# A change to a kernel

A Trainium2 kernel in Tile for eight cores. Each change is traced through the code before it is run; then its result is given, and at the end why.

## The inputs

From the reference program:

~~~python
kernel_name = 'mk_hybrid_d1_jaxref_r8_ac2b22'
~~~

The reference program's inputs, by name, type and shape, before any split over the cores:

~~~text
L0_attn_a_x: bfloat16 [4, 512, 128]
L0_attn_a_norm_weight: bfloat16 [128]
L0_attn_a_w_qkv: bfloat16 [384, 128]
L0_attn_a_temperature: bfloat16 [8, 1, 1]
L0_attn_a_w_out: bfloat16 [128, 128]
L0_attn_b_W_qkv: bfloat16 [128, 384]
L0_attn_b_b_qkv: bfloat16 [384]
L0_attn_b_W_proj: bfloat16 [128, 128]
L0_attn_b_b_proj: bfloat16 [128]
L0_ffn_router_w: bfloat16 [8, 128]
L0_ffn_actor_w1: bfloat16 [50, 128]
L0_ffn_actor_b1: bfloat16 [50]
L0_ffn_actor_w2: bfloat16 [6, 50]
L0_ffn_actor_b2: bfloat16 [6]
L0_ffn_gate_w: bfloat16 [8, 336, 128]
L0_ffn_up_w: bfloat16 [8, 336, 128]
L0_ffn_down_w: bfloat16 [8, 128, 336]
~~~

## The kernel

This version passes the check below. Lines that stand in the diff are not repeated here, as marked.

~~~python
import math
from concourse import bass, mybir
from concourse.masks import make_identity
from concourse.replica_groups import *
from concourse.libnrt import *
dt = mybir.dt
A = mybir.AluOpType
F = mybir.ActivationFunctionType
AX = mybir.AxisListType
BF, H16, F32 = dt.bfloat16, dt.float16, dt.float32
GRP = [list(range(8))]
NEG = -1e30
SC = 8 ** -0.5
T1, T2, T3, T4 = -math.log(9.0), -math.log(3.0), math.log(0.85 / 0.15), math.log(19.0)
GS = 2.0 ** -9
def input_shard_spec():
    c8 = ("core_a", "core_b", "hbm")
    return {
        "L0_attn_a_x": (("core_a", "core_b"), None, None),
        "L0_ffn_gate_w": (c8, None, None),
        "L0_ffn_up_w": (c8, None, None),
        "L0_ffn_down_w": (c8, None, None),
    }
def popc(m):
    return bin(m).count("1")
def kernel(tc, ins, outs):
    nc = tc.nc
    V, S, P, T = nc.vector, nc.scalar, nc.gpsimd, nc.tensor
    xin = ins["L0_attn_a_x"]
    out = outs[0]
    with tc.sbuf_pool(name="c", bufs=1) as c, tc.sbuf_pool(name="w", bufs=3) as w, \
            tc.psum_pool(name="pt", bufs=2) as pt, tc.psum_pool(name="pg", bufs=2) as pg, \
            tc.psum_pool(name="pu", bufs=2) as pu, tc.psum_pool(name="po", bufs=2) as po:
        pr = pt
# ... lines 35 to 81 stand in the diff
        V.memset(eps5[:], 1e-5)
        onesh = sb([128, 128], H16, "onesh")
# ... lines 84 to 99 stand in the diff
        for src, dst in ((gw, myg), (uw, myu)):
            ps = pt.tile([128, 336], BF, name="tp")
            for t in range(3):
                T.transpose(ps[:, t * 112:(t + 1) * 112], src[:, t, :], idb[:112, :112])
            S.copy(out=dst[:], in_=ps[:])
        ps = pt.tile([112, 3, 128], BF, name="tp")
        dw3 = dw[:].rearrange("h (p t) -> h t p", t=3)
        for t in range(3):
            T.transpose(ps[:, t, :], dw3[:, t, :], idb[:])
        S.copy(out=myd[:], in_=ps[:])
        allg = sb([128, 8, 336], BF, "allg")
        allu = sb([128, 8, 336], BF, "allu")
        alld = sb([112, 8, 384], BF, "alld")
        with tc.collective(replica_groups=GRP, shared_outs=[allg[:], allu[:], alld[:]], sems=3) as cc:
            i1 = cc.remote_dma_broadcast_einops(allg[:], myg[:], remote_sem=cc.sems[0], repeat="R p f -> S p R f")
            i2 = cc.remote_dma_broadcast_einops(allu[:], myu[:], remote_sem=cc.sems[1], repeat="R p f -> S p R f")
            i3 = cc.remote_dma_broadcast_einops(alld[:], myd[:].rearrange("p t h -> p (t h)"), remote_sem=cc.sems[2], repeat="R p f -> S p R f")
# ... lines 117 to 148 stand in the diff
        S.copy(out=woT[:], in_=ps[:])
        etmp = sb([128, 1], F32, "etmp")
        V.tensor_scalar(out=etmp[:], in0=tpb[:], scalar1=math.log(1.0 / GS), scalar2=None, op0=A.add)
        G = pg.tile([128, 128], F32, name="g")
        for t in range(4):
            T.matmul(G[:], lhsT=z[:, t, :], rhs=z[:, t, :], start=(t == 0), stop=(t == 3))
# ... lines 155 to 185 stand in the diff
        Bp = pu.tile([128, 128], F32, name="u")
# ... lines 187 to 217 stand in the diff
        wbT = sb([128, 3, 128], BF, "wbT")
        V.tensor_copy(out=wbT[:], in_=ps[:])
        ps = pg.tile([128, 2, 128], F32, name="g")
        T.matmul(ps[:, 0, :], lhsT=wbT[:, 0, :], rhs=wbT[:, 1, :], start=True, stop=True)
        T.matmul(ps[:, 1, :], lhsT=wbT[:, 2, :], rhs=wp[:], start=True, stop=True)
# ... lines 223 to 230 stand in the diff
        T.matmul(ps[:, 2:3], lhsT=bqb[:, 0, :], rhs=bq3[:, 1:2], start=True, stop=True)
        T.matmul(ps[:, 4:132], lhsT=bqb[:, 1, :], rhs=wp[:], start=True, stop=False)
        T.matmul(ps[:, 4:132], lhsT=onesb[0:1, :], rhs=bp[:], start=False, stop=True)
        ub = sb([128, 3], F32, "ub")
        V.tensor_copy(out=ub[:], in_=ps[:, 0:3])
        wqbk = sb([128, 1], H16, "wqbk")
        V.tensor_copy(out=wqbk[:], in_=ps[:, 1:2])
        bvp = sb([128, 128], F32, "bvp")
        V.tensor_copy(out=bvp[:], in_=ps[:, 4:132])
        idm = sb([128, 3, 128], BF, "idm")
        for i, cf in enumerate((2.0, 7.0, 5.0)):
# ... lines 242 to 315 stand in the diff
            ex = w.tile([128, 2, 8], F32, name="ex")
            V.scalar_tensor_tensor(out=ex[:], in0=dd[:], scalar=1.0, in1=den[:], op0=A.add, op1=A.mult)
# ... lines 318 to 366 stand in the diff
        V.tensor_copy(out=zb[:], in_=ps[:])
        with tc.collective(replica_groups=GRP, shared_outs=[zp[:]], sems=1, alternate_barrier_sems=True) as cc:
            for arm in tc.SwitchCoreId([mybir.EngineType.Pool], n=128):
                me = arm.logical % 8
                base = arm.logical - me
                tgt = logical_to_physical_core_id(base + (me ^ 1))
                pa = PhysicalAddress.from_phys(tgt, node_id=arm.pa.node_id)
# ... lines 374 to 415 stand in the diff
            S.activation(out=pe[:], in_=f[:], func=F.Exp, scale=0.1, bias=fm[:], accum_out=ss[:])
            V.reciprocal(out=ss[:], in_=ss[:])
            ps = pt.tile([128, 4, 128], H16, name="tp")
            for t in range(4):
                T.transpose(ps[:, t, :], pe[:, t * 128:(t + 1) * 128], idh[:])
            pT = w.tile([128, 4, 128], H16, name="pT")
            V.tensor_copy(out=pT[:], in_=ps[:])
            ac = po.tile([128, 128], F32, name="o")
            for t in range(4):
                T.matmul(ac[:], lhsT=pT[:, t, :], rhs=vv[:, t, :], start=(t == 0), stop=(t == 3))
            V.scalar_tensor_tensor(out=x3[:, j, :], in0=ac[:], scalar=ss[:], in1=x2b[:, j, :], op0=A.mult, op1=A.add)
        O = ffn(x3, 2)
        x4o = sb([128, 256], BF, "x4o")
        for j in range(2):
            V.tensor_tensor(out=x4o[:, j * 128:(j + 1) * 128], in0=x3[:, j, :], in1=O[j][:], op=A.add)
        allx = sb([128, 8, 256], BF, "allx")
        with tc.collective(replica_groups=GRP, shared_outs=[allx[:]], sems=1) as cc:
            i1 = cc.remote_dma_broadcast_einops(allx[:], x4o[:], remote_sem=cc.sems[0], repeat="R p f -> S p R f")
            cc.wait_inc(cc.sems[0], i1, acquire=[allx[:]])
        ov = out.rearrange("b (p f) c -> p b (f c)", f=4)
        nc.sync.dma_start(out=ov[:, 0:2], in_=allx[:].rearrange("p (b s) f -> p b (s f)", b=4)[:, 0:2])
        nc.scalar.dma_start(out=ov[:, 2:4], in_=allx[:].rearrange("p (b s) f -> p b (s f)", b=4)[:, 2:4])
~~~

## The check

Each version is built for the chip and then run in the instruction-level simulator with its race detector on. The run must end, and the outputs must be finite and agree with the reference within bounds. A version can fail by a data race, a semaphore race, a deadlock, NaN or inf, wrong values, a read of memory that it has not written, or a refusal by the build. The simulator fills memory that was never written with NaN and refuses most reads of bytes that still belong to an earlier tile. Tile gives a tile its slot at its first write; tiles of one tag take their slots in the order in which the code first writes them, while other ready work may be reordered; a deadlock over slots is found when the kernel is built.

## Change 1, to the kernel above

~~~diff
--- before.py
+++ after.py
@@ -35,47 +35,50 @@
         def sb(shape, d, name):
             return c.tile(shape, d, name=name)
         x4 = sb([128, 4, 128], BF, "x4")
-        nc.sync.dma_start(out=x4[:], in_=xin[0].rearrange("(p t) c -> p t c", t=4))
+        gw = sb([112, 3, 128], BF, "gw")
+        uw = sb([112, 3, 128], BF, "uw")
+        dw = sb([128, 336], BF, "dw")
         wqkv = sb([128, 3, 128], BF, "wqkv")
+        nwb = sb([128, 1], BF, "nwb")
+        tpb = sb([128, 1], BF, "tpb")
+        wo = sb([128, 128], BF, "wo")
+        w1 = sb([50, 128], BF, "w1")
+        rw = sb([8, 128], BF, "rw")
+        w2 = sb([6, 50], BF, "w2")
+        b1b = sb([128, 1], BF, "b1b")
+        b2b = sb([1, 6], BF, "b2b")
+        wb = sb([128, 3, 128], BF, "wb")
+        wp = sb([128, 128], BF, "wp")
+        bq3 = sb([128, 3], BF, "bq3")
+        bp = sb([1, 128], BF, "bp")
+        b1x = ins["L0_ffn_actor_b1"].rearrange("(p o) -> p o", o=1)
+        tp = ins["L0_attn_a_temperature"].rearrange("h a b -> h (a b)")
+        L = nc.sync.dma_start
+        L(out=x4[:], in_=xin[0].rearrange("(p t) c -> p t c", t=4))
+        nc.scalar.dma_start(out=gw[:], in_=ins["L0_ffn_gate_w"][0].rearrange("(p t) h -> p t h", t=3))
+        L(out=uw[:], in_=ins["L0_ffn_up_w"][0].rearrange("(p t) h -> p t h", t=3))
         nc.scalar.dma_start(out=wqkv[:], in_=ins["L0_attn_a_w_qkv"].rearrange("(k p) c -> p k c", k=3))
-        gw = sb([112, 3, 128], BF, "gw")
-        nc.sync.dma_start(out=gw[:], in_=ins["L0_ffn_gate_w"][0].rearrange("(p t) h -> p t h", t=3))
-        uw = sb([112, 3, 128], BF, "uw")
-        nc.scalar.dma_start(out=uw[:], in_=ins["L0_ffn_up_w"][0].rearrange("(p t) h -> p t h", t=3))
-        dw = sb([128, 336], BF, "dw")
-        nc.sync.dma_start(out=dw[:], in_=ins["L0_ffn_down_w"][0])
-        nwb = sb([128, 1], BF, "nwb")
-        nc.scalar.dma_start(out=nwb[:], in_=ins["L0_attn_a_norm_weight"].rearrange("(p o) -> p o", o=1))
-        tpb = sb([128, 1], BF, "tpb")
-        tp = ins["L0_attn_a_temperature"].rearrange("h a b -> h (a b)")
-        nc.sync.dma_start(out=tpb[:], in_=tp.unsqueeze(1).to_broadcast([8, 16, 1]))
-        wo = sb([128, 128], BF, "wo")
-        nc.scalar.dma_start(out=wo[:], in_=ins["L0_attn_a_w_out"][:, :])
-        w1 = sb([50, 128], BF, "w1")
-        nc.sync.dma_start(out=w1[:], in_=ins["L0_ffn_actor_w1"][:, :])
-        rw = sb([8, 128], BF, "rw")
-        nc.sync.dma_start(out=rw[:], in_=ins["L0_ffn_router_w"][:, :])
-        w2 = sb([6, 50], BF, "w2")
-        nc.sync.dma_start(out=w2[:], in_=ins["L0_ffn_actor_w2"][:, :])
-        b1b = sb([50, 1], BF, "b1b")
-        nc.sync.dma_start(out=b1b[:], in_=ins["L0_ffn_actor_b1"].rearrange("(p o) -> p o", o=1))
-        b2b = sb([1, 6], BF, "b2b")
-        nc.sync.dma_start(out=b2b[:], in_=ins["L0_ffn_actor_b2"].rearrange("(o p) -> o p", o=1))
-        wb = sb([128, 3, 128], BF, "wb")
-        nc.scalar.dma_start(out=wb[:], in_=ins["L0_attn_b_W_qkv"].rearrange("d (k e) -> d k e", k=3))
-        wp = sb([128, 128], BF, "wp")
-        nc.scalar.dma_start(out=wp[:], in_=ins["L0_attn_b_W_proj"][:, :])
-        bq3 = sb([128, 3], BF, "bq3")
-        nc.scalar.dma_start(out=bq3[:], in_=ins["L0_attn_b_b_qkv"].rearrange("(k p) -> p k", p=128))
-        bp = sb([1, 128], BF, "bp")
-        nc.scalar.dma_start(out=bp[:], in_=ins["L0_attn_b_b_proj"].rearrange("(o p) -> o p", o=1))
+        L(out=dw[:], in_=ins["L0_ffn_down_w"][0])
+        L(out=nwb[:], in_=ins["L0_attn_a_norm_weight"].rearrange("(p o) -> p o", o=1))
+        L(out=tpb[:], in_=tp.unsqueeze(1).to_broadcast([8, 16, 1]))
+        L(out=wo[:], in_=ins["L0_attn_a_w_out"][:, :])
+        L(out=w1[:], in_=ins["L0_ffn_actor_w1"][:, :])
+        L(out=rw[:], in_=ins["L0_ffn_router_w"][:, :])
+        V.memset(b1b[:], 8.0)
+        L(out=b1b[0:50], in_=b1x)
+        L(out=b1b[64:114], in_=b1x)
+        L(out=w2[:], in_=ins["L0_ffn_actor_w2"][:, :])
+        L(out=b2b[:], in_=ins["L0_ffn_actor_b2"].rearrange("(o p) -> o p", o=1))
+        L(out=wb[:], in_=ins["L0_attn_b_W_qkv"].rearrange("d (k e) -> d k e", k=3))
+        L(out=wp[:], in_=ins["L0_attn_b_W_proj"][:, :])
+        L(out=bq3[:], in_=ins["L0_attn_b_b_qkv"].rearrange("(k p) -> p k", p=128))
+        L(out=bp[:], in_=ins["L0_attn_b_b_proj"].rearrange("(o p) -> o p", o=1))
         hv = nc.vector.partition_id() % 2
+        S.preload_act_table_set("natural_log_exp_and_others")
         idb = sb([128, 128], BF, "idb")
         make_identity(nc, idb[:])
         idh = sb([128, 128], H16, "idh")
-        P.tensor_copy(out=idh[:], in_=idb[:])
-        idf = sb([128, 128], F32, "idf")
-        P.tensor_copy(out=idf[:], in_=idb[:])
+        make_identity(nc, idh[:])
         eps11 = sb([128, 1], F32, "eps11")
         V.memset(eps11[:], 1e-11)
         eps5 = sb([128, 1], F32, "eps5")
@@ -84,16 +87,34 @@
         V.memset(onesh[:], 1.0)
         onesb = sb([128, 128], BF, "onesb")
         V.memset(onesb[:], 1.0)
+        w1p = sb([64, 128], BF, "w1p")
+        V.memset(w1p[:], 0.0)
         mask = sb([128, 8, 16], F32, "mask")
         P.memset(mask[:], 0.0)
         P.affine_select(out=mask[:], in_=mask[:], compare_op=A.is_ge, fill=NEG, base=0,
                         pattern=[[-16, 8], [0, 16]], channel_multiplier=1)
         P.affine_select(out=mask[:], in_=mask[:], compare_op=A.is_ge, fill=NEG, base=15,
                         pattern=[[16, 8], [0, 16]], channel_multiplier=-1)
-        tri = sb([128, 8, 8], F32, "tri")
+        tri = sb([128, 2, 8, 8], F32, "tri")
         P.memset(tri[:], 0.0)
         for e in range(1, 8):
-            P.memset(tri[:, e, 0:e], 1.0)
+            P.memset(tri[:, :, e, 0:e], 1.0)
+        idf = sb([128, 128], F32, "idf")
+        P.tensor_copy(out=idf[:], in_=idb[:])
+        mv = sb([128, 4, 2], F32, "mv")
+        z = sb([128, 4, 128], H16, "z")
+        rs = sb([128, 4], F32, "rs")
+        st4 = sb([128, 4, 6], F32, "st4")
+        for t in range(4):
+            V.bn_stats(out=st4[:, t, :], in_=x4[:, t, :])
+        for t in range(4):
+            V.bn_aggr(out=mv[:, t, :], in_=st4[:, t, :])
+        lnv = sb([128, 4], F32, "lnv")
+        S.activation(out=lnv[:], in_=mv[:, :, 1], func=F.Ln, scale=1.0 + 1e-6, bias=eps11[:])
+        S.activation(out=rs[:], in_=lnv[:], func=F.Exp, scale=-0.5)
+        for t in range(4):
+            V.tensor_scalar(out=z[:, t, :], in0=x4[:, t, :], scalar1=mv[:, t, 0:1], scalar2=rs[:, t:t + 1],
+                            op0=A.subtract, op1=A.mult)
         myg = sb([128, 336], BF, "myg")
         myu = sb([128, 336], BF, "myu")
         myd = sb([112, 3, 128], BF, "myd")
@@ -117,32 +138,14 @@
             cc.wait_inc(cc.sems[0], i1, acquire=[allg[:]])
             cc.wait_inc(cc.sems[1], i2, acquire=[allu[:]])
             cc.wait_inc(cc.sems[2], i3, acquire=[alld[:]])
-        mv = sb([128, 4, 2], F32, "mv")
-        z = sb([128, 4, 128], H16, "z")
-        rs = sb([128, 4], F32, "rs")
-        for t in range(4):
-            st = w.tile([128, 6], F32, name="bst")
-            V.bn_stats(out=st[:], in_=x4[:, t, :])
-            V.bn_aggr(out=mv[:, t, :], in_=st[:])
-        lnv = sb([128, 4], F32, "lnv")
-        S.activation(out=lnv[:], in_=mv[:, :, 1], func=F.Ln, scale=1.0 + 1e-6, bias=eps11[:])
-        S.activation(out=rs[:], in_=lnv[:], func=F.Exp, scale=-0.5)
-        for t in range(4):
-            V.tensor_scalar(out=z[:, t, :], in0=x4[:, t, :], scalar1=mv[:, t, 0:1], scalar2=rs[:, t:t + 1],
-                            op0=A.subtract, op1=A.mult)
-        xo = sb([128, 2, 128], F32, "xo")
-        zo = sb([128, 2, 128], H16, "zo")
-        V.tensor_copy(out=zo[:], in_=z[:, bass.ds(hv * 2, 2), :])
-        V.tensor_copy(out=xo[:], in_=x4[:, bass.ds(hv * 2, 2), :])
         nw = sb([128, 1], F32, "nw")
         V.tensor_copy(out=nw[:], in_=nwb[:])
-        wqkT = sb([128, 256], H16, "wqkT")
-        ps = pt.tile([128, 256], BF, name="tp")
-        for k in range(2):
-            T.transpose(ps[:, k * 128:(k + 1) * 128], wqkv[:, k, :], idb[:])
-        V.tensor_scalar(out=wqkT[:], in0=ps[:], scalar1=nw[:], scalar2=None, op0=A.mult)
-        wv = sb([128, 128], H16, "wv")
-        P.tensor_copy(out=wv[:], in_=wqkv[:, 2, :])
+        wT = sb([128, 3, 128], H16, "wT")
+        ps = pt.tile([128, 3, 128], BF, name="tp")
+        for k in range(3):
+            T.transpose(ps[:, k, :], wqkv[:, k, :], idb[:])
+        V.tensor_scalar(out=wT[:], in0=ps[:], scalar1=nw[:], scalar2=None, op0=A.mult)
+        wqkT = wT[:, 0:2, :].rearrange("p k o -> p (k o)")
         woT = sb([128, 128], H16, "woT")
         ps = pt.tile([128, 128], BF, name="tp")
         T.transpose(ps[:], wo[:], idb[:])
@@ -155,31 +158,33 @@
         Gs = sb([128, 128], H16, "Gs")
         V.tensor_scalar(out=Gs[:], in0=G[:], scalar1=GS, scalar2=None, op0=A.mult)
         GW = pu.tile([128, 256], F32, name="u")
-        T.matmul(GW[:], lhsT=Gs[:], rhs=wqkT[:], start=True, stop=True)
+        T.matmul(GW[:], lhsT=Gs[:], rhs=wqkT, start=True, stop=True)
+        prod = sb([128, 256], H16, "prod")
+        V.tensor_tensor(out=prod[:], in0=GW[:], in1=wqkT, op=A.mult)
         gwk = sb([128, 128], H16, "gwk")
         S.copy(out=gwk[:], in_=GW[:, 128:256])
-        prod = sb([128, 256], H16, "prod")
-        V.tensor_tensor(out=prod[:], in0=GW[:], in1=wqkT[:], op=A.mult)
         NR = pr.tile([128, 130], F32, name="tp")
+        T.matmul(NR[:, 0:128], lhsT=onesh[:], rhs=prod[:, 128:256], start=True, stop=True)
         T.matmul(NR[:, 128:129], lhsT=prod[:, 0:128], rhs=onesh[:, 0:1], start=True, stop=True)
-        T.matmul(NR[:, 0:128], lhsT=onesh[:], rhs=prod[:, 128:256], start=True, stop=True)
         nrm = sb([128, 130], F32, "nrm")
         V.tensor_scalar(out=nrm[:, 0:129], in0=NR[:, 0:129], scalar1=1e-24 * GS, scalar2=None, op0=A.max)
         S.activation(out=nrm[:, 0:129], in_=nrm[:, 0:129], func=F.Ln, scale=1.0 / GS)
         rk = sb([128, 128], F32, "rk")
         rq = sb([128, 1], F32, "rq")
+        S.activation(out=rk[:], in_=nrm[:, 0:128], func=F.Exp, scale=-0.5)
         S.activation(out=rq[:], in_=nrm[:, 128:129], func=F.Exp, scale=-0.5, bias=etmp[:])
-        S.activation(out=rk[:], in_=nrm[:, 0:128], func=F.Exp, scale=-0.5)
         SS = pg.tile([128, 128], F32, name="g")
-        T.matmul(SS[:], lhsT=wqkT[:, 0:128], rhs=gwk[:], start=True, stop=True)
+        T.matmul(SS[:], lhsT=wT[:, 0, :], rhs=gwk[:], start=True, stop=True)
         lg = sb([128, 128], F32, "lg")
-        V.scalar_tensor_tensor(out=lg[:], in0=SS[:], scalar=rq[:], in1=rk[:], op0=A.mult, op1=A.mult)
+        V.tensor_tensor(out=lg[:], in0=SS[:], in1=rk[:], op=A.mult)
         mx = sb([128, 1], F32, "mx")
-        V.tensor_tensor(out=lg[:], in0=lg[:], in1=mask[:].rearrange("p a b -> p (a b)"), op=A.add)
-        V.reduce_max(out=mx[:], in_=lg[:], axis=AX.X, negate=True)
+        V.tensor_tensor_reduce(out=lg[:], in0=lg[:], in1=mask[:].rearrange("p a b -> p (a b)"), scale=1.0,
+                               scalar=-3e38, op0=A.add, op1=A.max, accum_out=mx[:])
+        nmx = sb([128, 1], F32, "nmx")
+        V.tensor_scalar(out=nmx[:], in0=mx[:], scalar1=rq[:], scalar2=-1.0, op0=A.mult, op1=A.mult)
         at = sb([128, 128], F32, "at")
         sm = sb([128, 1], F32, "sm")
-        S.activation(out=at[:], in_=lg[:], func=F.Exp, bias=mx[:], accum_out=sm[:])
+        S.activation(out=at[:], in_=lg[:], func=F.Exp, bias=nmx[:], scale=rq[:], accum_out=sm[:])
         V.reciprocal(out=sm[:], in_=sm[:])
         ath = sb([128, 128], H16, "ath")
         V.tensor_scalar(out=ath[:], in0=at[:], scalar1=sm[:], scalar2=None, op0=A.mult)
@@ -187,31 +192,47 @@
         T.matmul(Bp[:], lhsT=ath[:], rhs=woT[:], start=True, stop=True)
         Bh = sb([128, 128], H16, "Bh")
         V.tensor_copy(out=Bh[:], in_=Bp[:])
-        Mp = pg.tile([128, 128], F32, name="g")
-        T.matmul(Mp[:], lhsT=wv[:], rhs=Bh[:], start=True, stop=True)
-        Mh = sb([128, 128], H16, "Mh")
-        V.tensor_scalar(out=Mh[:], in0=Mp[:], scalar1=nw[:], scalar2=None, op0=A.mult)
+        zo = sb([128, 2, 128], H16, "zo")
+        V.tensor_copy(out=zo[:], in_=z[:, bass.ds(hv * 2, 2), :])
+        xo = sb([128, 2, 128], BF, "xo")
+        V.tensor_copy(out=xo[:], in_=x4[:, bass.ds(hv * 2, 2), :])
         ps = pt.tile([128, 256], H16, name="tp")
         for j in range(2):
             T.transpose(ps[:, j * 128:(j + 1) * 128], zo[:, j, :], idh[:])
         zoT = sb([128, 256], H16, "zoT")
-        V.tensor_copy(out=zoT[:], in_=ps[:])
-        Y = po.tile([128, 2, 128], F32, name="o")
-        for j in range(2):
-            T.matmul(Y[:, j, :], lhsT=zoT[:, j * 128:(j + 1) * 128], rhs=Mh[:], start=True, stop=True)
+        S.copy(out=zoT[:], in_=ps[:])
+        ps = pt.tile([128, 256], F32, name="tp")
+        T.matmul(ps[:], lhsT=wT[:, 2, :], rhs=zoT[:], start=True, stop=True)
+        vT = sb([128, 256], H16, "vT")
+        S.copy(out=vT[:], in_=ps[:])
         x1 = sb([128, 2, 128], F32, "x1")
-        V.tensor_tensor(out=x1[:], in0=Y[:], in1=xo[:], op=A.add)
-        ps = pt.tile([128, 64], BF, name="tp")
-        T.transpose(ps[:, 0:50], w1[:], idb[:50, :50])
-        T.transpose(ps[:, 50:58], rw[:], idb[:8, :8])
-        rwf = sb([128, 64], F32, "rwf")
-        V.tensor_copy(out=rwf[:, 0:58], in_=ps[:, 0:58])
-        ps = pt.tile([50, 6], BF, name="tp")
-        T.transpose(ps[:], w2[:], idb[:6, :6])
-        w2f = sb([50, 6], F32, "w2f")
-        V.tensor_scalar(out=w2f[:], in0=ps[:], scalar1=0.5, scalar2=None, op0=A.mult)
-        b1f = sb([50, 1], F32, "b1f")
+        for j in range(2):
+            Y = po.tile([128, 128], F32, name="o")
+            T.matmul(Y[:], lhsT=vT[:, j * 128:(j + 1) * 128], rhs=Bh[:], start=True, stop=True)
+            V.tensor_tensor(out=x1[:, j, :], in0=Y[:], in1=xo[:, j, :], op=A.add)
+        V.tensor_copy(out=w1p[0:50, :], in_=w1[:])
+        ps = pt.tile([128, 72], BF, name="tp")
+        T.transpose(ps[:, 0:64], w1p[:], idb[:64, :64])
+        T.transpose(ps[:, 64:72], rw[:], idb[:8, :8])
+        rwT = sb([128, 72], BF, "rwT")
+        V.tensor_copy(out=rwT[:], in_=ps[:])
+        b1f = sb([128, 1], F32, "b1f")
         V.tensor_copy(out=b1f[:], in_=b1b[:])
+        w2n = sb([8, 64], F32, "w2n")
+        V.memset(w2n[:], 0.0)
+        V.tensor_scalar(out=w2n[0:6, 0:50], in0=w2[:], scalar1=0.5, scalar2=None, op0=A.mult)
+        b2c = sb([1, 8], F32, "b2c")
+        V.memset(b2c[:], -1e4)
+        V.tensor_copy(out=b2c[:, 0:6], in_=b2b[:])
+        ps = pt.tile([128, 8], F32, name="tp")
+        pick = sb([1, 64], F32, "pick")
+        V.memset(pick[:], 0.0)
+        V.memset(pick[:, 50:51], 1.0 / 16)
+        for o in (0, 64):
+            T.matmul(ps[o:o + 64, :], lhsT=w2n[:], rhs=idf[0:8, 0:8], start=True, stop=False)
+            T.matmul(ps[o:o + 64, :], lhsT=pick[:], rhs=b2c[:], start=False, stop=True)
+        w2f = sb([128, 8], F32, "w2f")
+        V.tensor_copy(out=w2f[:], in_=ps[:])
         ps = pt.tile([128, 3, 128], BF, name="tp")
         for k in range(3):
             T.transpose(ps[:, k, :], wb[:, k, :], idb[:])
@@ -223,8 +244,8 @@
         AV = sb([128, 2, 128], H16, "AV")
         V.tensor_copy(out=AV[:], in_=ps[:])
         bqb = sb([128, 2, 128], BF, "bqb")
-        P.tensor_scalar(out=bqb[:, 0, :], in0=onesb[:], scalar1=bq3[:, 0:1], scalar2=None, op0=A.mult)
-        P.tensor_scalar(out=bqb[:, 1, :], in0=onesb[:], scalar1=bq3[:, 2:3], scalar2=None, op0=A.mult)
+        P.tensor_copy(out=bqb[:, 0, :], in_=bq3[:, 0:1].to_broadcast([128, 128]))
+        P.tensor_copy(out=bqb[:, 1, :], in_=bq3[:, 2:3].to_broadcast([128, 128]))
         ps = pu.tile([128, 132], F32, name="u")
         T.matmul(ps[:, 0:1], lhsT=wbT[:, 1, :], rhs=bq3[:, 0:1], start=True, stop=True)
         T.matmul(ps[:, 1:2], lhsT=wbT[:, 0, :], rhs=bq3[:, 1:2], start=True, stop=True)
@@ -242,74 +263,63 @@
             P.tensor_scalar(out=idm[:, i, :], in0=idb[:], scalar1=cf, scalar2=None, op0=A.mult)
         def ln_stats(x, n):
             m = sb([128, 2, 2], F32, f"mv{n}")
-            for j in range(2):
-                st = w.tile([128, 6], F32, name="bst")
-                V.bn_stats(out=st[:], in_=x[:, j, :])
-                V.bn_aggr(out=m[:, j, :], in_=st[:])
+            st = sb([128, 2, 6], F32, f"bst{n}")
             lv = sb([128, 2], F32, f"lv{n}")
             r = sb([128, 2], F32, f"r{n}")
+            for j in range(2):
+                V.bn_stats(out=st[:, j, :], in_=x[:, j, :])
+                V.bn_aggr(out=m[:, j, :], in_=st[:, j, :])
             S.activation(out=lv[:], in_=m[:, :, 1], func=F.Ln, bias=eps5[:])
             S.activation(out=r[:], in_=lv[:], func=F.Exp, scale=-0.5)
             return m, r
         def ffn(x, n):
             m, r = ln_stats(x, f"f{n}")
+            S.preload_act_table_set("silu_and_others")
             zf = sb([128, 2, 128], F32, f"zf{n}")
-            zh = sb([128, 2, 128], H16, f"zh{n}")
+            ps = pt.tile([128, 256], F32, name="tp")
             for j in range(2):
                 V.tensor_scalar(out=zf[:, j, :], in0=x[:, j, :], scalar1=m[:, j, 0:1], scalar2=r[:, j:j + 1],
                                 op0=A.subtract, op1=A.mult)
-            P.tensor_copy(out=zh[:], in_=zf[:])
-            ps = pt.tile([128, 256], F32, name="tp")
-            for j in range(2):
                 T.transpose(ps[:, j * 128:(j + 1) * 128], zf[:, j, :], idf[:])
             zT = sb([128, 256], H16, f"zT{n}")
-            S.copy(out=zT[:], in_=ps[:])
-            zTf = sb([128, 256], F32, f"zTf{n}")
-            V.tensor_copy(out=zTf[:], in_=ps[:])
-            R = pr.tile([128, 512], F32, name="tp")
-            T.matmul(R[0:50, 256:512], lhsT=rwf[:, 0:50], rhs=zTf[:], start=True, stop=True)
-            for j in range(2):
-                T.matmul(R[:, j * 8:(j + 1) * 8], lhsT=zTf[:, j * 128:(j + 1) * 128], rhs=rwf[:, 50:58], start=True, stop=True)
-            a1 = w.tile([50, 256], F32, name="a1")
-            V.tensor_scalar(out=a1[:], in0=R[0:50, 256:512], scalar1=b1f[:], scalar2=None, op0=A.add)
-            a2 = w.tile([50, 256], F32, name="a2")
-            V.tensor_tensor(out=a2[:], in0=a1[:], in1=a1[:], op=A.mult)
-            V.tensor_scalar(out=a2[:], in0=a2[:], scalar1=0.044715, scalar2=1.0, op0=A.mult, op1=A.add)
-            V.tensor_tensor(out=a2[:], in0=a2[:], in1=a1[:], op=A.mult)
-            th = w.tile([50, 256], F32, name="th")
-            S.activation(out=th[:], in_=a2[:], func=F.Tanh, scale=math.sqrt(2.0 / math.pi))
-            ge = w.tile([50, 256], F32, name="ge")
-            V.scalar_tensor_tensor(out=ge[:], in0=th[:], scalar=1.0, in1=a1[:], op0=A.add, op1=A.mult)
+            V.tensor_copy(out=zT[:], in_=ps[:])
+            zL = sb([128, 256], H16, f"zL{n}")
+            V.tensor_tensor(out=zL[:], in0=ps[:], in1=zT[:], op=A.subtract)
+            zh = sb([128, 2, 128], H16, f"zh{n}")
+            P.tensor_copy(out=zh[:], in_=zf[:])
+            R = pr.tile([128, 144], F32, name="tp")
+            for j in range(2):
+                cj = slice(j * 128, (j + 1) * 128)
+                for src, a, b in ((zT, True, False), (zL, False, True)):
+                    T.matmul(R[:, j * 8:(j + 1) * 8], lhsT=src[:, cj], rhs=rwT[:, 64:72], start=a, stop=b)
+                for src, a, b in ((zT, True, False), (zL, False, True)):
+                    T.matmul(R[j * 64:(j + 1) * 64, 16:144], lhsT=rwT[:, 0:64], rhs=src[:, cj], start=a, stop=b)
             lgt = w.tile([128, 2, 8], F32, name="lgt")
             V.tensor_copy(out=lgt[:], in_=R[:, 0:16].rearrange("p (a b) -> p a b", a=2))
-            KL = pt.tile([128, 2, 8], F32, name="tp")
-            for j in range(2):
-                T.matmul(KL[:, j, 0:6], lhsT=ge[:, j * 128:(j + 1) * 128], rhs=w2f[:], start=True, stop=False)
-                T.matmul(KL[:, j, 0:6], lhsT=onesb[0:1, :], rhs=b2b[:], start=False, stop=True)
-            kl = w.tile([128, 2, 8], F32, name="kl")
-            V.memset(kl[:], -1e30)
-            V.tensor_scalar(out=kl[:, :, 0:6], in0=KL[:, :, 0:6], scalar1=30.0, scalar2=-30.0, op0=A.min, op1=A.max)
-            km = w.tile([128, 2, 8], F32, name="km")
-            ki = w.tile([128, 2, 8], dt.uint32, name="ki")
-            for j in range(2):
-                V.max(out=km[:, j, :], in_=kl[:, j, :])
-                V.max_index(out=ki[:, j, :], in_max=km[:, j, :], in_values=kl[:, j, :])
-            kf = w.tile([128, 2], F32, name="kf")
-            V.tensor_copy(out=kf[:], in_=ki[:, :, 0])
-            cmp = w.tile([128, 2, 8, 2, 8], F32, name="cmp")
-            for j in range(2):
-                other = lgt[:, j, :].unsqueeze(1).to_broadcast([128, 8, 8])
-                mine = lgt[:, j, :].unsqueeze(2).to_broadcast([128, 8, 8])
-                V.tensor_tensor(out=cmp[:, j, :, 0, :], in0=other, in1=mine, op=A.is_gt)
-                V.tensor_tensor(out=cmp[:, j, :, 1, :], in0=other, in1=mine, op=A.is_equal)
-                V.tensor_tensor(out=cmp[:, j, :, 1, :], in0=cmp[:, j, :, 1, :], in1=tri[:], op=A.mult)
-            rank = w.tile([128, 2, 8], F32, name="rank")
-            V.reduce_sum(out=rank[:], in_=cmp[:].rearrange("p a e c f -> p a e (c f)"), axis=AX.X)
             lm = w.tile([128, 2], F32, name="lm")
             V.reduce_max(out=lm[:], in_=lgt[:], axis=AX.X)
             dd = w.tile([128, 2, 8], F32, name="dd")
             V.tensor_tensor(out=dd[:], in0=lgt[:], in1=lm[:].unsqueeze(2).to_broadcast([128, 2, 8]), op=A.subtract)
+            a1 = w.tile([128, 128], F32, name="a1")
+            V.tensor_scalar(out=a1[:], in0=R[:, 16:144], scalar1=b1f[:], scalar2=None, op0=A.add)
+            a2 = w.tile([128, 128], F32, name="a2")
+            V.tensor_tensor(out=a2[:], in0=a1[:], in1=a1[:], op=A.mult)
+            V.scalar_tensor_tensor(out=a2[:], in0=a2[:], scalar=1.0 / 0.044715, in1=a1[:], op0=A.add, op1=A.mult)
+            th = w.tile([128, 128], F32, name="th")
             S.activation(out=dd[:], in_=dd[:], func=F.Tanh, scale=0.5)
+            S.activation(out=th[:], in_=a2[:], func=F.Tanh, scale=0.044715 * math.sqrt(2.0 / math.pi))
+            ge = w.tile([128, 128], F32, name="ge")
+            V.scalar_tensor_tensor(out=ge[:], in0=th[:], scalar=1.0, in1=a1[:], op0=A.add, op1=A.mult)
+            KL = pt.tile([128, 2, 8], F32, name="tp")
+            for j in range(2):
+                T.matmul(KL[:, j, :], lhsT=ge[j * 64:(j + 1) * 64, :], rhs=w2f[j * 64:(j + 1) * 64, :], start=True, stop=True)
+            cmp = w.tile([128, 2, 8, 2, 8], F32, name="cmp")
+            other = lgt[:].unsqueeze(2).to_broadcast([128, 2, 8, 8])
+            mine = lgt[:].unsqueeze(3).to_broadcast([128, 2, 8, 8])
+            V.tensor_tensor(out=cmp[:, :, :, 1, :], in0=other, in1=mine, op=A.is_equal)
+            P.tensor_tensor(out=cmp[:, :, :, 1, :], in0=cmp[:, :, :, 1, :], in1=tri[:], op=A.mult)
+            V.tensor_tensor(out=cmp[:, :, :, 0, :], in0=other, in1=mine, op=A.is_gt)
+            rank = w.tile([128, 2, 8], F32, name="rank")
             den = w.tile([128, 2, 8], F32, name="den")
             V.tensor_scalar(out=den[:], in0=dd[:], scalar1=-1.0, scalar2=1.0, op0=A.mult, op1=A.add)
             V.reciprocal(out=den[:], in_=den[:])
@@ -318,49 +328,63 @@
             es = w.tile([128, 2], F32, name="es")
             V.reduce_sum(out=es[:], in_=ex[:], axis=AX.X)
             V.reciprocal(out=es[:], in_=es[:])
+            V.tensor_tensor(out=ex[:], in0=ex[:], in1=es[:].unsqueeze(2).to_broadcast([128, 2, 8]), op=A.mult)
+            V.reduce_sum(out=rank[:], in_=cmp[:].rearrange("p a e c f -> p a e (c f)"), axis=AX.X)
+            kl = w.tile([128, 2, 8], F32, name="kl")
+            V.tensor_scalar(out=kl[:], in0=KL[:], scalar1=30.0, scalar2=-30.0, op0=A.min, op1=A.max)
+            km = w.tile([128, 2, 8], F32, name="km")
+            ki = w.tile([128, 2, 8], dt.uint32, name="ki")
+            kf = w.tile([128, 2], F32, name="kf")
             sc = sb([128, 2, 8], F32, f"sc{n}")
             for j in range(2):
+                V.max(out=km[:, j, :], in_=kl[:, j, :])
+                V.max_index(out=ki[:, j, :], in_max=km[:, j, :], in_values=kl[:, j, :])
+            V.tensor_copy(out=kf[:], in_=ki[:, :, 0])
+            for j in range(2):
                 V.scalar_tensor_tensor(out=sc[:, j, :], in0=rank[:, j, :], scalar=kf[:, j:j + 1], in1=ex[:, j, :], op0=A.is_le, op1=A.mult)
-                V.tensor_scalar(out=sc[:, j, :], in0=sc[:, j, :], scalar1=es[:, j:j + 1], scalar2=None, op0=A.mult)
-            xsT = sb([128, 8, 256], H16, f"xsT{n}")
+            O = [po.tile([128, 128], F32, name="o") for _ in range(2)]
+            blocks = [(e, t) for e in range(8) for t in range(3)]
+            ss = []
+            for q in range(12):
+                g = pg.tile([128, 2, 256], F32, name="g")
+                for i, (e, t) in enumerate(blocks[2 * q:2 * q + 2]):
+                    T.matmul(g[0:112, i, :], lhsT=allg[:, e, t * 112:(t + 1) * 112], rhs=zT[:], start=True, stop=True)
+                s = w.tile([112, 2, 256], H16, name=f"s{q}")
+                S.activation(out=s[:], in_=g[0:112], func=F.Silu)
+                ss.append(s)
+            xsT = []
             for e in range(8):
                 xs = w.tile([128, 2, 128], H16, name="xs")
-                for j in range(2):
-                    P.tensor_scalar(out=xs[:, j, :], in0=zh[:, j, :], scalar1=sc[:, j, e:e + 1], scalar2=None, op0=A.mult)
+                P.tensor_tensor(out=xs[:], in0=zh[:], in1=sc[:, :, e:e + 1].to_broadcast([128, 2, 128]), op=A.mult)
                 ps = pt.tile([128, 256], H16, name="tp")
                 for j in range(2):
                     T.transpose(ps[:, j * 128:(j + 1) * 128], xs[:, j, :], idh[:])
-                V.tensor_copy(out=xsT[:, e, :], in_=ps[:])
-            O = [po.tile([128, 128], F32, name="o") for _ in range(2)]
-            blocks = [(e, t) for e in range(8) for t in range(3)]
+                t = w.tile([128, 256], H16, name=f"xsT{e}")
+                S.copy(out=t[:], in_=ps[:])
+                xsT.append(t)
             for q in range(12):
                 pair = blocks[2 * q:2 * q + 2]
-                g = pg.tile([128, 2, 256], F32, name="g")
                 u = pu.tile([128, 2, 256], F32, name="u")
                 for i, (e, t) in enumerate(pair):
-                    T.matmul(g[0:112, i, :], lhsT=allg[:, e, t * 112:(t + 1) * 112], rhs=zT[:], start=True, stop=True)
-                for i, (e, t) in enumerate(pair):
-                    T.matmul(u[0:112, i, :], lhsT=allu[:, e, t * 112:(t + 1) * 112], rhs=xsT[:, e, :], start=True, stop=True)
-                s = w.tile([112, 2, 256], H16, name="s")
-                S.activation(out=s[:], in_=g[0:112], func=F.Silu)
+                    T.matmul(u[0:112, i, :], lhsT=allu[:, e, t * 112:(t + 1) * 112], rhs=xsT[e][:], start=True, stop=True)
                 h = w.tile([112, 2, 256], H16, name="h")
-                V.tensor_tensor(out=h[:], in0=s[:], in1=u[0:112], op=A.mult)
-                for i, (e, t) in enumerate(pair):
-                    for j in range(2):
+                V.tensor_tensor(out=h[:], in0=ss[q][:], in1=u[0:112], op=A.mult)
+                for j in range(2):
+                    for i, (e, t) in enumerate(pair):
                         T.matmul(O[j][:], lhsT=h[:, i, j * 128:(j + 1) * 128], rhs=alld[:, e, t * 128:(t + 1) * 128],
                                  start=(q == 0 and i == 0), stop=(q == 11 and i == 1))
             return O
         O = ffn(x1, 1)
+        S.preload_act_table_set("natural_log_exp_and_others")
         x2 = sb([128, 2, 128], F32, "x2")
         for j in range(2):
             V.tensor_tensor(out=x2[:, j, :], in0=x1[:, j, :], in1=O[j][:], op=A.add)
         m, r = ln_stats(x2, "b")
         z3 = sb([128, 2, 128], H16, "z3")
+        ps = pt.tile([128, 256], H16, name="tp")
         for j in range(2):
             V.tensor_scalar(out=z3[:, j, :], in0=x2[:, j, :], scalar1=m[:, j, 0:1], scalar2=r[:, j:j + 1],
                             op0=A.subtract, op1=A.mult)
-        ps = pt.tile([128, 256], H16, name="tp")
-        for j in range(2):
             T.transpose(ps[:, j * 128:(j + 1) * 128], z3[:, j, :], idh[:])
         zb = sb([128, 256], H16, "zb")
         zp = sb([128, 256], H16, "zp")
@@ -374,42 +398,42 @@
                 mk = get_dma_mask_from_physical(arm.pa.phys, pa.phys)
                 cc.remote_dma(zp[:], zb[:], remote_sem=cc.sems[0], pid=pa.pnc, routing_id=pa.rid, dma_engine_mask=mk)
             cc.wait_inc(cc.sems[0], popc(mk), acquire=[zp[:]])
-        ps = pg.tile([128, 256], F32, name="g")
+        ps = pu.tile([128, 256], F32, name="u")
         T.matmul(ps[:], lhsT=AV[:, 0, :], rhs=zb[:], start=True, stop=True)
         qa = sb([128, 256], H16, "qa")
-        V.tensor_scalar(out=qa[:], in0=ps[:], scalar1=ub[:, 0:1], scalar2=None, op0=A.add)
+        S.activation(out=qa[:], in_=ps[:], func=F.Identity, bias=ub[:, 0:1])
         ps = pr.tile([128, 2], F32, name="tp")
         for j in range(2):
             T.matmul(ps[:, j:j + 1], lhsT=zb[:, j * 128:(j + 1) * 128], rhs=wqbk[:], start=True, stop=True)
-        cs = sb([128, 2], F32, "cs")
-        V.tensor_scalar(out=cs[:], in0=ps[:], scalar1=ub[:, 2:3], scalar2=None, op0=A.add)
         cs8 = sb([128, 2], F32, "cs8")
-        V.tensor_scalar(out=cs8[:], in0=cs[:], scalar1=SC, scalar2=None, op0=A.mult)
+        V.tensor_scalar(out=cs8[:], in0=ps[:], scalar1=ub[:, 2:3], scalar2=SC, op0=A.add, op1=A.mult)
         vv = sb([128, 4, 128], H16, "vv")
+        x3 = sb([128, 2, 128], F32, "x3")
+        x2b = sb([128, 2, 128], F32, "x2b")
+        for j in range(2):
+            P.tensor_tensor(out=x2b[:, j, :], in0=x2[:, j, :], in1=bvp[:], op=A.add)
+        mps = [pu.tile([128, 512], F32, name="u") for _ in range(2)]
+        xxs = [sb([128, 512], H16, f"xx{j}") for j in range(2)]
         for hh, zz in enumerate((zb, zp)):
-            ps = pu.tile([128, 2, 128], F32, name="u")
+            hs = slice(hh * 256, hh * 256 + 256)
+            for j in range(2):
+                sp = pg.tile([128, 256], F32, name="g")
+                T.matmul(sp[:], lhsT=qa[:, j * 128:(j + 1) * 128], rhs=zz[:], start=True, stop=True)
+                S.activation(out=xxs[j][:, hs], in_=sp[:], func=F.Identity, scale=SC, bias=cs8[:, j:j + 1])
+            for j in range(2):
+                for i, (th, op, ad, im) in enumerate(((T1, A.is_ge, 0.5, 0), (T2, A.is_ge, 0.0, 1), (T3, A.is_gt, 0.0, 2), (T4, A.is_gt, 0.0, 2))):
+                    ind = w.tile([128, 256], BF, name=f"ind{i}")
+                    V.tensor_scalar(out=ind[:], in0=xxs[j][:, hs], scalar1=th, scalar2=ad, op0=op, op1=A.add)
+                    T.matmul(mps[j][:, hs], lhsT=idm[:, im, :], rhs=ind[:], start=(i == 0), stop=(i == 3))
+            ps = po.tile([128, 2, 128], F32, name="o")
             for j in range(2):
                 T.matmul(ps[:, j, :], lhsT=zz[:, j * 128:(j + 1) * 128], rhs=AV[:, 1, :], start=True, stop=True)
             S.copy(out=vv[:, hh * 2:hh * 2 + 2, :], in_=ps[:])
-        x2b = sb([128, 2, 128], F32, "x2b")
-        for j in range(2):
-            P.tensor_tensor(out=x2b[:, j, :], in0=x2[:, j, :], in1=bvp[:], op=A.add)
-        x3 = sb([128, 2, 128], F32, "x3")
-        for j in range(2):
-            sp = pg.tile([128, 512], F32, name="g")
-            T.matmul(sp[:, 0:256], lhsT=qa[:, j * 128:(j + 1) * 128], rhs=zb[:], start=True, stop=True)
-            T.matmul(sp[:, 256:512], lhsT=qa[:, j * 128:(j + 1) * 128], rhs=zp[:], start=True, stop=True)
-            xx = w.tile([128, 512], F32, name="xx")
-            S.activation(out=xx[:], in_=sp[:], func=F.Identity, scale=SC, bias=cs8[:, j:j + 1])
-            mp = pu.tile([128, 512], F32, name="u")
-            for i, (th, op, im) in enumerate(((T1, A.is_ge, 0), (T2, A.is_ge, 1), (T3, A.is_gt, 2), (T4, A.is_gt, 2))):
-                ind = w.tile([128, 512], BF, name=f"ind{i}")
-                V.tensor_scalar(out=ind[:], in0=xx[:], scalar1=th, scalar2=None, op0=op)
-                T.matmul(mp[:], lhsT=idm[:, im, :], rhs=ind[:], start=(i == 0), stop=(i == 3))
+        for j in range(2):
             f = w.tile([128, 512], F32, name="f")
-            V.scalar_tensor_tensor(out=f[:], in0=mp[:], scalar=1.0, in1=xx[:], op0=A.add, op1=A.mult)
             fm = w.tile([128, 1], F32, name="fm")
-            V.reduce_max(out=fm[:], in_=f[:], axis=AX.X)
+            V.tensor_tensor_reduce(out=f[:], in0=mps[j][:], in1=xxs[j][:], scale=1.0, scalar=-3e38,
+                                   op0=A.mult, op1=A.max, accum_out=fm[:])
             V.tensor_scalar(out=fm[:], in0=fm[:], scalar1=-0.1, scalar2=None, op0=A.mult)
             pe = w.tile([128, 512], H16, name="pe")
             ss = w.tile([128, 1], F32, name="ss")
~~~

### Trace

1. The diff, in order.
 - Load hunk: input tiles are declared first and most loads go on sync; `b1b` becomes [128, 1] with a memset and two partial loads; `idh` is built directly; `S.preload_act_table_set` appears.
 - Constants: `w1p` [64, 128], `tri` [128, 2, 8, 8]; `idf` and the first layer norm move earlier.
 - Weight transposes: `wT` replaces `wqkT` and `wv`.
 - Attention a: reordered, `rq` is folded into the exponent, and `tensor_tensor_reduce` is used.
 - V path: `vT` and two `Y` tiles on tag "o"; the actor weights become `w2n`, `pick`, `b2c`, `w2f` [128, 8].
 - `bqb`: broadcast copies.
 - `ffn`: `zT` plus `zL`, `R` [128, 144], actor halves stacked on partitions 0-63 and 64-127, `KL`, tags `s0`..`s11` and `xsT0`..`xsT7`.
 - Attention b: `xxs` in fp16, two `mps` tiles on tag "u", halves by `hh`.

2. Are all `b1b` bytes written before `V.tensor_copy(out=b1f[:], in_=b1b[:])`? The memset covers 128 partitions, then `b1b[0:50]` and `b1b[64:114]` are loaded. Partitions 50-63 and 114-127 keep 8.0. Tile records the overlapping writes and the later read, so this closes.

3. Does the bias row work? `w1p` rows 50-63 are zero, so `R` there is 0 and `a1` is 8.0. The tanh saturates at 1 and `ge` is 16. `pick[:, 50:51]` is 1/16, so row 50 of `w2f` is b2/16, and its two pad columns are -1e4/16 = -625. The product gives b2 for columns 0-5 and -1e4 for columns 6-7, which clip to -30. Rows 51-63 of `w2f` are 0. An actor maximum at the clip would still have its first index among 0-5. The values close.

4. Building `w2f`: for `o` = 0 and 64, `lhsT=w2n[:]` has K = 8 from partition 0, and `pick` has K = 1 from partition 0. Both write `ps[o:o + 64, :]`. Every operand starts at row 0, so only the column tile changes, with output quadrants 0-1 then 2-3. The second `start=True` clears bits in its own quadrants only. This is sound.

5. Attention a: `lg` is now SS*rk plus mask, and `at` uses `scale=rq`, `bias=nmx` with nmx = -mx*rq. Since `rq` is an exponential it is positive, so the maximum stays the maximum, and -1e30 entries go to zero. The V path gives vT = wT[:, 2]ᵀ·zoT, then vTᵀ·Bh, the same product as before. Both agree.

6. `R` in `ffn`: for j = 0, two matmuls write columns 0-7 on all partitions, then two write columns 16-143 on partitions 0-63. For j = 1, columns 8-15 on all partitions, then partitions 64-127. Does a later `start=True` wipe an open group? Each start/stop pair is issued together, so bits cleared later belong to closed groups and the data stays. All `lhsT` operands have K = 128 from partition 0, hence full row height. Closed. `R` is fully written before `R[:, 16:144]` is read.

7. `KL`, the next matmul pair:
 `T.matmul(KL[:, j, :], lhsT=ge[j * 64:(j + 1) * 64, :], rhs=w2f[j * 64:(j + 1) * 64, :], start=True, stop=True)`.
 Trip j = 0 contracts partitions 0-63 and writes columns 0-7 of partitions 0-127. Trip j = 1 contracts partitions 64-127 and writes columns 8-15 of the same partitions. `KL` is 2*8*4 = 64 bytes per partition, one bank. So two row tiles, at rows 0 and 64, write one bank in all four quadrants, back to back.

8. Is anything between the two? Both read `ge`, written by one whole-tile instruction, and `w2f`, finished long before; both become ready together. They are neighbours on the tensor queue with no wait between them. The Trainium skill's tensor engine page says matmuls on distinct row groups run concurrently, starting about 4 ns apart, while completing in program order. Its PSUM page says different row tiles cannot access one bank at the same time, that software must order them, and that such a pair raises a collision at 4 or more fp32 columns. Here each writes 8 columns. Tile gives two tensor instructions of one bank queue order only, which does not cover row tiles. No line closes this.

9. Did the old kernel have this pattern? The old pair took `ge[:, j * 128:(j + 1) * 128]`, partitions 0-49, both from row 0. The hazard is new. The pair runs in both `ffn(x1, 1)` and `ffn(x3, 2)`.

10. Slots of tag "tp" in `ffn`, bufs 2: transposes of `zf`, then `R`, then `KL`, then eight `xs` transposes. `KL` needs the first slot, freed by `zT` and `zL`; the first `xs` tile needs `R`'s slot, freed by `lgt` and `a1`; the second needs `KL`'s, freed by `kl`. None of these reads waits on a later tile. The g loop on two slots is drained by Silu into twelve separate tags. No cycle.

11. Attention b slots: `mps` takes both "u" slots after `qa` reads the earlier one; nothing else uses "u" until they are read. `ps` on "o" cycles through `S.copy`. Each `mps` half is a closed group of four, and the hh = 1 start leaves the hh = 0 data alone. The offset 0.5 times 2.0 supplies the former added 1. Rounding `xxs` to fp16 can move values near thresholds, a small effect.

12. Engine legality: `P.tensor_tensor` and `P.tensor_copy` touch SBUF only. `zL` and the second reduce each take one PSUM input. New SBUF growth is some tens of KiB, with no total formed here. Validity of table set names is not decided by the printed lines.

13. Weighing: step 7 is met in the first `ffn`, wherever the two matmuls issue together, which the queue makes certain. The remaining risks closed or are minor. The forecast is a PSUM bank conflict between the two `KL` matmuls.

Verdict before the run: it fails with a data race (chance of passing: 17 in 100).

### Result

The version failed with a data race.

~~~text
concourse.bass_interp.WorkerRaceCondition: Worker process crashed during simulation: 1 (exit code 1), 3 (exit code 1), 4 (exit code 1), 6 (exit code 1), 7 (exit code 1)
Worker 1 raised bass_rust.PsumBankConflict: PSUM bank conflict (core 0): PE WRITE(tp_416) and the earlier PE WRITE(tp_416) both use PSUM bank 0, partitions 0-31, and nothing orders them: the earlier instruction is PE instruction #113 and engine PE is only synchronized with PE instructions through #108. PSUM collision: two Tensor Engine matmuls from different row tiles (stationary operands at SBUF partitions 0 and 64, tiling mode 64x128) write the same PSUM bank quadrant (partitions 0-127 and 0-127) without ordering. The PE array runs different row tiles of one tiling mode concurrently; on trn2 [cut]
Prior Instruction I-417 :  PE Matmult wait:S[DVE_88]>=68 out=[dt.float32@tp_416_set:[[16, 128], [1, 8]]] in=[dt.float32@w2f_336_set:[[8, 64], [1, 8]], dt.float32@ge_414_set:[[128, 64], [1, 128]]] start_tensor_calc=True stop_tensor_calc=True tile_size=(64, 128) tile_position=(0, 0)  layer=timed_kernel
Current Instruction I-418 :  PE Matmult out=[dt.float32@tp_416_set+8:[[16, 128], [1, 8]]] in=[dt.float32@w2f_336_set+512:[[8, 64], [1, 8]], dt.float32@ge_414_set+8192:[[128, 64], [1, 128]]] start_tensor_calc=True stop_tensor_calc=True tile_size=(64, 128) tile_position=(64, 0)  update:S[PE_88]+=2 layer=timed_kernel
Prior Instruction Traceback:
File "kernel.py", line 377, in kernel
O = ffn(x1, 1)
File "kernel.py", line 315, in ffn
T.matmul(KL[:, j, :], lhsT=ge[j * 64:(j + 1) * 64, :], rhs=w2f[j * 64:(j + 1) * 64, :], start=True, stop=True)
~~~

## Trying a fix

Step 7 already found this fault: I-417 and I-418 are the `KL` matmuls for `j` = 0 and 1, from partitions 0 and 64, both writing `tp_416` in bank 0, with PE synchronized only through #108. Separate PSUM tiles supply distinct banks without undoing the stacked halves.

~~~diff
--- before.py
+++ after.py
@@ -311,7 +311,7 @@
             ge = w.tile([128, 128], F32, name="ge")
             V.scalar_tensor_tensor(out=ge[:], in0=th[:], scalar=1.0, in1=a1[:], op0=A.add, op1=A.mult)
-            KL = pt.tile([128, 2, 8], F32, name="tp")
-            for j in range(2):
-                T.matmul(KL[:, j, :], lhsT=ge[j * 64:(j + 1) * 64, :], rhs=w2f[j * 64:(j + 1) * 64, :], start=True, stop=True)
+            KL = [pt.tile([128, 8], F32, name="tp") for _ in range(2)]
+            for j in range(2):
+                T.matmul(KL[j][:], lhsT=ge[j * 64:(j + 1) * 64, :], rhs=w2f[j * 64:(j + 1) * 64, :], start=True, stop=True)
             cmp = w.tile([128, 2, 8, 2, 8], F32, name="cmp")
             other = lgt[:].unsqueeze(2).to_broadcast([128, 2, 8, 8])
@@ -332,5 +332,6 @@
             V.reduce_sum(out=rank[:], in_=cmp[:].rearrange("p a e c f -> p a e (c f)"), axis=AX.X)
             kl = w.tile([128, 2, 8], F32, name="kl")
-            V.tensor_scalar(out=kl[:], in0=KL[:], scalar1=30.0, scalar2=-30.0, op0=A.min, op1=A.max)
+            for j in range(2):
+                V.tensor_scalar(out=kl[:, j, :], in0=KL[j][:], scalar1=30.0, scalar2=-30.0, op0=A.min, op1=A.max)
             km = w.tile([128, 2, 8], F32, name="km")
             ki = w.tile([128, 2, 8], dt.uint32, name="ki")
~~~

The two live tiles hold separate banks, so the row tiles no longer meet, in either `ffn` call. `KL[0]` takes the slot freed by `zT` and `zL`; `KL[1]` takes that of `R`, freed by `lgt` and `a1`, which `ge` needs anyway. The `xs` transposes wait for the `kl` writes, so no slot cycle forms and PSUM does not grow. A hidden fault in attention b, or fp16 rounding of `xxs` near a threshold, is the main remaining risk. Chance of passing: 80 in 100.

The patched version passed the check.

The pass confirms that separate tiles for the two `KL` outputs close the reported conflict, and that no slot deadlock or second fault stood behind it; the patched version was not run on a chip. One remark of the try is too wide: `ge` needs `a1`, but not `lgt`, so `KL[1]` waits for one read of `R` that `ge` does not need; that read waits on no later tile, and no cycle comes of it. The patch cures the fault: the row tiles write different banks and the stacked halves stay. It gives up the shared `KL` tile and the single clip into `kl`, now two instructions. Another place to mend would be the `w2f` layout: block-diagonal and [128, 16], with zeros outside the two blocks, it would let one matmul contract all 128 partitions.

## Why change 1 failed

The deciding rule is on the Trainium skill's PSUM page: different row tiles of one tiling mode must not write one bank in the same 32-partition quadrant at the same time, and software must order them; here disjoint columns do not help. The kernel before the change was protected because every operand of its `KL` matmuls started at partition 0: `ge` and `w2f` lay on partitions 0-49, and the bias matmuls read partition 0.

A chip would be harmed: the PSUM page measured such pairs raising error 1004 at 4 or more fp32 columns, and each here writes 8.

The trace in hindsight. The forecast was right. Steps 7 and 8 decided it, and the message confirms them.

Step 1 is false on one point: it says that `idf` moves earlier, but the diff moves `idf` from just after `idh` to after the `tri` memsets, which is later; only the first layer norm moves earlier. Nothing in the fault turns on this. Step 10 holds: with two slots and the order transposes, `R`, `KL`, `xs`, each tile finds a slot that earlier reads free, and the program was built without a deadlock over slots.

The result settles the doubts of step 12 about SBUF size and table set names: the program was built with both and simulated, and the patched version keeps the same table set names. Step 11 called the effect of fp16 rounding near thresholds small without working it out; the patched version keeps the rounding and its outputs agree within the bounds.

To carry over. When matmuls of one tiling mode contract different row tiles, such as two halves stacked on partitions 0-63 and 64-127, check whether they write one PSUM bank in the same 32-partition quadrant: queue order does not keep different row tiles of one tiling mode apart, even on disjoint columns. Give each row tile its own PSUM tile, or put a real wait between the two writes.
